# A change to a kernel

A Trainium2 kernel in Tile for eight cores. Each change is traced through the code before it is run; then its result is given, and at the end why.

## The inputs

From the reference program:

~~~python
kernel_name = 'mk_decoder_preln_d1_seqx_r4_de9f5f'
~~~

The reference program's inputs, by name, type and shape, before any split over the cores:

~~~text
x: bfloat16 [16, 128, 256]
ctx_512: bfloat16 [16, 128, 128]
L0_attn_Wq: bfloat16 [8, 16, 256, 64]
L0_attn_bq: bfloat16 [8, 16, 64]
L0_attn_Wk: bfloat16 [8, 16, 256, 64]
L0_attn_bk: bfloat16 [8, 16, 64]
L0_attn_Wv: bfloat16 [8, 16, 256, 64]
L0_attn_bv: bfloat16 [8, 16, 64]
L0_attn_Wo: bfloat16 [8, 1024, 256]
L0_attn_bo: bfloat16 [8, 256]
L0_attn_ln1_s: bfloat16 [8, 256]
L0_attn_ln1_b: bfloat16 [8, 256]
L0_attn_W1: bfloat16 [8, 256, 1024]
L0_attn_b1: bfloat16 [8, 1024]
L0_attn_W2: bfloat16 [8, 1024, 256]
L0_attn_b2: bfloat16 [8, 256]
L0_attn_ln2_s: bfloat16 [8, 256]
L0_attn_ln2_b: bfloat16 [8, 256]
L0_xattn_Wq: bfloat16 [256, 256]
L0_xattn_bq: bfloat16 [256]
L0_xattn_Wk: bfloat16 [128, 256]
L0_xattn_bk: bfloat16 [256]
L0_xattn_Wv: bfloat16 [128, 256]
L0_xattn_bv: bfloat16 [256]
L0_xattn_Wo: bfloat16 [256, 256]
L0_xattn_bo: bfloat16 [256]
L0_ffn_gate_w: bfloat16 [8, 256]
L0_ffn_shared_gate: bfloat16 [512, 256]
L0_ffn_shared_up: bfloat16 [512, 256]
L0_ffn_shared_down: bfloat16 [256, 512]
L0_ffn_r_gate: bfloat16 [8, 512, 256]
L0_ffn_r_up: bfloat16 [8, 512, 256]
L0_ffn_r_down: bfloat16 [8, 256, 512]
~~~

## The kernel

This version passes the check below.

~~~python
from contextlib import ExitStack
import concourse.bass as bass
import concourse.tile as tile
from concourse import mybir
from concourse.masks import make_identity
from concourse.kernels.custom_comms.mesh import tile_mesh_allgather_device
A = mybir.AluOpType
AF = mybir.ActivationFunctionType
F32 = mybir.dt.float32
BF = mybir.dt.bfloat16
X = mybir.AxisListType.X
NL = 8
LNEXP = "natural_log_exp_and_others"
GELU = "gelu_apprx_tanh_and_others"
SILU = "silu_and_others"
EXPT = "exp_and_others"
def input_shard_spec():
    s = ("core_a", "core_b", "hbm")
    return {"x": (s, None, None), "ctx_512": (s, None, None)}
def kernel(tc, ins, outs):
    nc = tc.nc
    ins = {k: v[:] for k, v in ins.items()}
    outs = [o[:] for o in outs]
    with (
        nc.allow_low_precision(reason="bf16 matmul operands"),
        tc.tile_pool(name="const", bufs=1) as cp,
        tc.tile_pool(name="wts", bufs=2) as wp,
        tc.tile_pool(name="act", bufs=2) as ap,
        tc.tile_pool(name="moe", bufs=1) as mp,
        ExitStack() as es,
        tc.manual_schedule(),
    ):
        body(tc, nc, ins, outs, cp, wp, ap, mp, es)
def body(tc, nc, ins, outs, cp, wp, ap, mp, es):
    V, S, G, T, D = nc.vector, nc.scalar, nc.gpsimd, nc.tensor, nc.sync
    P = {}
    def pools(k):
        if k:
            es.pop_all().close()
        if k:
            P["acc"] = es.enter_context(tc.tile_pool(name="ps3", bufs=1, space=bass.MemoryType.PSUM))
        P["ps"] = es.enter_context(tc.tile_pool(name=f"ps{k}", bufs=5 if k else 6, space=bass.MemoryType.PSUM))
        P["ps2"] = es.enter_context(tc.tile_pool(name=f"psb{k}", bufs=2, space=bass.MemoryType.PSUM))
    pools(0)
    def big():
        return P["ps"].tile([128, 512], F32, name="big")
    def small(shape, dt=F32):
        return P["ps2"].tile(shape, dt, name="sm")
    mm = T.matmul
    x0 = cp.tile([128, 2, 256], BF, name="x0")
    D.dma_start(x0[:], ins["x"].rearrange("b p d -> p b d"))
    brow = cp.tile([128, 1024], BF, name="brow")
    V.memset(brow[:], 1.0)
    brow2 = cp.tile([128, 1024], BF, name="brow2")
    V.memset(brow2[:], 1.0)
    rows = cp.tile([128, 128], BF, name="rows")
    V.memset(rows[:], 0.0)
    def load_wx(l, w, n):
        t = wp.tile([128, 2, 1024], BF, name=n)
        for kt in range(2):
            D.dma_start(t[:, kt, :].rearrange("p (h k) -> p h k", h=16),
                        ins["L0_attn_" + n][l, :, kt * 128:(kt + 1) * 128, :].rearrange("h p k -> p h k"))
        w[n] = t
    def load_w(l, w, part):
        if part == 0:
            load_wx(l, w, "Wk")
            load_wx(l, w, "Wq")
        elif part == 1:
            load_wx(l, w, "Wv")
            t = wp.tile([128, 8, 256], BF, name="Wo")
            D.dma_start(t[:], ins["L0_attn_Wo"][l].rearrange("(t p) n -> p t n", p=128))
            w["Wo"] = t
        else:
            t = wp.tile([128, 2, 1024], BF, name="W1")
            D.dma_start(t[:], ins["L0_attn_W1"][l].rearrange("(t p) n -> p t n", p=128))
            w["W1"] = t
            t = wp.tile([128, 8, 256], BF, name="W2")
            D.dma_start(t[:], ins["L0_attn_W2"][l].rearrange("(t p) n -> p t n", p=128))
            w["W2"] = t
            t = wp.tile([128, 4, 256], BF, name="lnb")
            for i, n in enumerate(("ln1_s", "ln1_b", "ln2_s", "ln2_b")):
                D.dma_start(t[:, i, :], ins["L0_attn_" + n][l:l + 1, :].broadcast_to([128, 256]))
            w["lnb"] = t
    W = {l: {} for l in range(NL)}
    D.dma_start(brow[0:8, :], ins["L0_attn_bk"].rearrange("l h k -> l (h k)"))
    D.dma_start(brow[16:24, :], ins["L0_attn_bq"].rearrange("l h k -> l (h k)"))
    load_w(0, W[0], 0)
    S.preload_act_table_set(LNEXP)
    D.dma_start(rows[0:64, :], ins["L0_attn_bv"].rearrange("l h k -> (l h k)").rearrange("(r c) -> r c", c=128))
    D.dma_start(brow2[32:40, 0:256], ins["L0_attn_bo"])
    D.dma_start(brow2[24:32, :], ins["L0_attn_b1"])
    D.dma_start(brow2[40:48, 0:256], ins["L0_attn_b2"])
    D.dma_start(brow2[48:49, 0:256], ins["L0_xattn_bo"].unsqueeze(0))
    load_w(0, W[0], 1)
    load_w(0, W[0], 2)
    ident = cp.tile([128, 128], BF, name="ident")
    make_identity(nc, ident[:])
    mhalf = cp.tile([128, 1], F32, name="mhalf")
    G.memset(mhalf[:], -0.5)
    onecol = cp.tile([128, 1], BF, name="onecol")
    G.memset(onecol[:], 1.0)
    selk = cp.tile([128, 8], BF, name="selk")
    G.tensor_tensor(selk[:], ident[:, 0:8], ident[:, 8:9].broadcast_to([128, 8]), A.add)
    def sel(r):
        return ident[:, r:r + 1].broadcast_to([128, 128])
    bvh = cp.tile([128, 64], F32, name="bvh")
    def stats(z, eps):
        st = ap.tile([128, 6], F32, name="st", bufs=4)
        V.bn_stats(st[:], z)
        mv = ap.tile([128, 2], F32, name="mv", bufs=6)
        V.bn_aggr(mv[:], st[:])
        ve = ap.tile([128, 1], F32, name="ve", bufs=4)
        G.tensor_scalar_add(ve[:], mv[:, 1:2], eps)
        rs = ap.tile([128, 1], F32, name="rs", bufs=6)
        G.tensor_tensor(rs[:], ve[:], mhalf[:], A.pow)
        return mv, rs
    def xhat(z, mv, rs):
        xh = ap.tile([128, 256], BF, name="xh", bufs=3)
        V.tensor_scalar(xh[:], z, mv[:, 0:1], rs[:], A.subtract, A.mult)
        return xh
    def tp(xh):
        pt = small([128, 2, 128], BF)
        for kt in range(2):
            T.transpose(pt[:, kt, :], xh[:, kt * 128:(kt + 1) * 128], ident[:])
        return pt
    def evac(pt):
        x = ap.tile([128, 2, 128], BF, name="xT", bufs=4)
        V.tensor_copy(x[:], pt[:])
        return x
    def ln_a(z, mv, w, lnb):
        t = ap.tile([128, 256], F32, name="lt", bufs=3)
        V.scalar_tensor_tensor(t[:], z, mv[:, 0:1], lnb[:, w, :], A.subtract, A.mult)
        return t
    def ln_b(t, rs, w, lnb):
        xh = ap.tile([128, 256], BF, name="xh", bufs=3)
        V.scalar_tensor_tensor(xh[:], t[:], rs[:], lnb[:, w + 1, :], A.mult, A.add)
        return xh
    def resid(t, rs, w, lnb):
        r1 = ap.tile([128, 256], F32, name="r1", bufs=2)
        G.tensor_scalar(r1[:], t[:], rs[:], None, A.mult)
        r3 = ap.tile([128, 256], F32, name="r3", bufs=4)
        G.tensor_add(r3[:], r1[:], lnb[:, w + 1, :])
        return r3
    xT, res = {}, {}
    s0 = [stats(x0[:, b, :], 1e-5) for b in range(2)]
    xh0 = [xhat(x0[:, b, :], *s0[b]) for b in range(2)]
    for b in range(2):
        pt = tp(xh0[b])
        xT[b] = evac(pt)
    for b in range(2):
        r = ap.tile([128, 256], F32, name="r3", bufs=4)
        G.tensor_scalar(r[:], x0[:, b, :], s0[b][0][:, 0:1], s0[b][1][:], A.subtract, A.mult)
        res[b] = r
    def pcols():
        pcol_ps = small([128, 128], BF)
        T.transpose(pcol_ps[:], rows[:], ident[:])
        V.tensor_scalar_mul(bvh[:], pcol_ps[:, 0:64], 0.5)
    pk, pq, stt = {}, {}, {0: {}, 1: {}}
    def prefK(b, l):
        ks = []
        for j in range(2):
            k = big()
            mm(k[:], selk[:, l:l + 1].broadcast_to([128, 128]), brow[:, j * 512:(j + 1) * 512], start=True, stop=False)
            ks.append(k)
        pk[b] = ks
    def prefF(r, br):
        qs = []
        for j in range(2):
            q = big()
            for f in range(4):
                fc = slice((j * 4 + f) * 128, (j * 4 + f + 1) * 128)
                mm(q[:, f * 128:(f + 1) * 128], br[:, fc], sel(r), start=(f == 0), stop=False)
            qs.append(q)
        return qs
    def mainK(b, l, j):
        for kt in range(2):
            mm(pk[b][j][:], xT[b][:, kt, :], W[l]["Wk"][:, kt, j * 512:(j + 1) * 512], start=False, stop=(kt == 1))
    def mainF(q, w, x, j):
        for f in range(4):
            fc = slice((j * 4 + f) * 128, (j * 4 + f + 1) * 128)
            for kt in range(2):
                mm(q[:, f * 128:(f + 1) * 128], w[:, kt, fc], x[:, kt, :], start=False, stop=(f == 3 and kt == 1))
    def zadd(b):
        z = ap.tile([128, 256], F32, name="z", bufs=4)
        V.tensor_add(z[:], stt[b]["g"][:], res[b][:])
        stt[b]["z"] = z
    extras = {}
    def run_extra(n, slot):
        for f in extras.get((n, slot), ()):
            f()
    def half(n):
        x, xl = n % 2, n // 2
        y, yl = (n - 1) % 2, (n - 1) // 2
        has_x, has_y = n < 2 * NL, n >= 1
        nx, nl = (n + 1) % 2, (n + 1) // 2
        has_n = n + 1 < 2 * NL
        d, w = stt[x], W[xl] if has_x else None
        dy, wy = stt[y], W[yl] if has_y else None
        if n % 2 == 0 and xl + 1 < NL:
            load_w(xl + 1, W[xl + 1], 0)
            load_w(xl + 1, W[xl + 1], 1)
            load_w(xl + 1, W[xl + 1], 2)
        run_extra(n, "dma")
        if has_x:
            es = []
            for j in range(2):
                mainK(x, xl, j)
                e = ap.tile([128, 512], F32, name="e")
                S.activation(e[:], pk[x][j][:], AF.Exp, bias=-1.0)
                es.append(e)
        if has_y:
            mv, rs = stats(dy["z"][:], 1e-6)
            lt = ln_a(dy["z"][:], mv, 0, wy["lnb"])
        if has_x:
            aqs, lqs = [], []
            for j in range(2):
                mainF(pq[x][j], w["Wq"], xT[x], j)
                aq = ap.tile([128, 512], BF, name="aq")
                S.activation(aq[:], pq[x][j][:], AF.Abs)
                aqs.append(aq)
            vs = []
            for j in range(2):
                v = big()
                for kt in range(2):
                    mm(v[:], xT[x][:, kt, :], w["Wv"][:, kt, j * 512:(j + 1) * 512], start=(kt == 0), stop=(kt == 1))
                vs.append(v)
            ph = ap.tile([128, 1024], BF, name="phi")
            pp = ap.tile([128, 1024], BF, name="pp")
            V.scalar_tensor_tensor(ph[:, 0:512], es[0][:], 1.0, pk[x][0][:], A.min, A.max)
        if has_y:
            xh = ln_b(lt, rs, 0, wy["lnb"])
            res[y] = resid(lt, rs, 0, wy["lnb"])
            pt = tp(xh)
        if has_x:
            V.scalar_tensor_tensor(ph[:, 512:1024], es[1][:], 1.0, pk[x][1][:], A.min, A.max)
            sm = small([128, 16])
            for f in range(8):
                mm(sm[:, f:f + 1], ph[:, f * 128:(f + 1) * 128], onecol[:], start=True, stop=True)
            for j in range(2):
                lq = ap.tile([128, 512], F32, name="lq")
                S.activation(lq[:], aqs[j][:], AF.Ln, bias=1.0)
                lqs.append(lq)
        def ppm(j):
            V.tensor_mul(pp[:, j * 512:(j + 1) * 512], ph[:, j * 512:(j + 1) * 512], vs[j][:])
        if has_x:
            ppm(0)
            sk = ap.tile([128, 8], F32, name="sk")
            V.tensor_scalar_max(sk[:], sm[:, 0:8], 1e-30)
        if has_y:
            xT[y] = evac(pt)
            hp = prefF(24 + yl, brow2)
        if has_x:
            lng = ap.tile([128, 8], F32, name="lng")
            S.activation(lng[:], sk[:], AF.Ln, scale=1e6)
            zs = []
            for j in range(2):
                z = ap.tile([128, 512], F32, name="zq", bufs=4)
                V.tensor_tensor(z[:], lqs[j][:], pq[x][j][:], A.min)
                zs.append(z)
                if j == 0:
                    ppm(1)
            S.preload_act_table_set(GELU)
        if has_y:
            h = ap.tile([128, 8, 128], BF, name="hT")
            for j in range(2):
                mainF(hp[j], wy["W1"], xT[y], j)
                S.activation(h[:, j * 4:(j + 1) * 4, :], hp[j][:].rearrange("p (a t) -> p a t", a=4), AF.Gelu_apprx_tanh)
        if n == 0:
            pcols()
        if has_x:
            z2 = []
            for j in range(2):
                t = ap.tile([128, 4, 128], F32, name="z2")
                G.tensor_tensor(t[:], zs[j][:].rearrange("p (a t) -> p a t", a=4),
                                lng[:, 4 * j:4 * j + 4].unsqueeze(2).broadcast_to([128, 4, 128]), A.add)
                z2.append(t)
            rk = ap.tile([128, 8], F32, name="rk")
            V.reciprocal(rk[:], sk[:])
            for f in range(8):
                mm(sm[:, 8 + f:9 + f], pp[:, f * 128:(f + 1) * 128], onecol[:], start=True, stop=True)
            c1 = ap.tile([128, 8], F32, name="c1")
            V.scalar_tensor_tensor(c1[:], sm[:, 8:16], 0.5, rk[:], A.mult, A.mult)
            ch = ap.tile([128, 8], F32, name="ch")
            V.tensor_add(ch[:], c1[:], bvh[:, xl * 8:(xl + 1) * 8])
        if has_y:
            y2 = small([128, 256])
            mm(y2[:], sel(40 + yl), brow2[:, 0:256], start=True, stop=False)
            for f in range(4):
                mm(y2[:], h[:, f, :], wy["W2"][:, f, :], start=False, stop=False)
            for f in range(4, 8):
                mm(y2[:], h[:, f, :], wy["W2"][:, f, :], start=False, stop=(f == 7))
        if has_x:
            att = ap.tile([128, 8, 128], BF, name="att")
            th0 = ap.tile([128, 4, 128], F32, name="th")
            S.activation(th0[:], z2[0][:], AF.Tanh, scale=0.5)
            if has_n:
                prefK(nx, nl)
            yo = small([128, 256])
            mm(yo[:], sel(32 + xl), brow2[:, 0:256], start=True, stop=False)
        if has_y:
            g = ap.tile([128, 256], F32, name="g", bufs=3)
            S.activation(g[:], y2[:], AF.Gelu_apprx_tanh)
            dy["g"] = g
        if has_x:
            th1 = ap.tile([128, 4, 128], F32, name="th")
            S.activation(th1[:], z2[1][:], AF.Tanh, scale=0.5)
            def attn(j, th):
                V.scalar_tensor_tensor(att[:, j * 4:(j + 1) * 4, :], th[:], 1.0,
                                       ch[:, j * 4:(j + 1) * 4].unsqueeze(2).broadcast_to([128, 4, 128]), A.add, A.mult)
                for f in range(4 * j, 4 * j + 4):
                    mm(yo[:], att[:, f, :], w["Wo"][:, f, :], start=False, stop=(f == 7))
            attn(0, th0)
        if has_y:
            zadd(y)
            z = dy["z"]
            mv, rs = stats(z[:], 1e-6)
        if has_x:
            attn(1, th1)
        if has_y:
            lt = ln_a(z[:], mv, 2, wy["lnb"])
        if has_x:
            g = ap.tile([128, 256], F32, name="g", bufs=3)
            S.activation(g[:], yo[:], AF.Gelu_apprx_tanh)
            d["g"] = g
            if has_n:
                S.preload_act_table_set(LNEXP)
                if not has_y:
                    pq[nx] = prefF(16 + nl, brow)
        if has_y:
            if yl < NL - 1:
                xh = ln_b(lt, rs, 2, wy["lnb"])
                pt = tp(xh)
                if has_n:
                    pq[nx] = prefF(16 + nl, brow)
            else:
                t = ap.tile([128, 256], F32, name="x1")
                V.scalar_tensor_tensor(t[:], lt[:], rs[:], x0b[y][:], A.mult, A.add)
                x1[y] = t
        if has_y and yl < NL - 1:
            xT[y] = evac(pt)
            res[y] = resid(lt, rs, 2, wy["lnb"])
        if has_x:
            zadd(x)
        run_extra(n, "end")
    kblk, vaug, XW = {}, {}, {}
    pc2 = cp.tile([128, 128], F32, name="pc2")
    identf = cp.tile([128, 128], F32, name="identf")
    prio = cp.tile([128, 8], F32, name="prio")
    nms = [cp.tile([128, 128], BF, name=f"nm{b}") for b in range(2)]
    scps = [cp.tile([128, 128], BF, name=f"scp{b}") for b in range(2)]
    hmask = cp.tile([128, 8], F32, name="hmask")
    rows2 = cp.tile([128, 128], BF, name="rows2")
    x0b, x1, x2 = {}, {}, {}
    def xdma():
        G.memset(rows2[:], 0.0)
        for i, n in enumerate(("bq", "bk", "bv")):
            D.dma_start(rows2[2 * i:2 * i + 2, :], ins["L0_xattn_" + n].rearrange("(r c) -> r c", c=128))
        for kt in range(2):
            D.dma_start(rows2[8 + 8 * kt:16 + 8 * kt, :], ins["L0_ffn_gate_w"][:, kt * 128:(kt + 1) * 128])
        for nm_, shp, src in (("ctx", [128, 2, 128], ins["ctx_512"].rearrange("b p d -> p b d")),
                              ("xwk", [128, 256], ins["L0_xattn_Wk"]),
                              ("xwv", [128, 256], ins["L0_xattn_Wv"]),
                              ("xwq", [128, 2, 256], ins["L0_xattn_Wq"].rearrange("(t p) n -> p t n", p=128)),
                              ("xwo", [128, 2, 256], ins["L0_xattn_Wo"].rearrange("(t p) n -> p t n", p=128))):
            t = cp.tile(shp, BF, name=nm_)
            D.dma_start(t[:], src)
            XW[nm_] = t
    def xmisc():
        hm1 = cp.tile([128, 8], F32, name="hm1")
        G.memset(hm1[:], 1.0)
        G.affine_select(out=hm1[:], in_=hm1[:], pattern=[[-16, 8]], compare_op=A.is_ge, fill=0.0, base=0, channel_multiplier=1)
        G.affine_select(out=hmask[:], in_=hm1[:], pattern=[[16, 8]], compare_op=A.is_ge, fill=0.0, base=15, channel_multiplier=-1)
        G.tensor_copy(identf[:], ident[:])
        for e in range(8):
            G.memset(prio[:, e:e + 1], float(8 - e))
        for b in range(2):
            G.memset(nms[b][:], 0.0)
            G.memset(scps[b][:], 0.0)
        p2 = small([128, 128], BF)
        T.transpose(p2[:], rows2[:], ident[:])
        V.tensor_copy(pc2[:], p2[:])
    cTs = {}
    def xctx(b):
        cps = small([128, 128], BF)
        T.transpose(cps[:], XW["ctx"][:, b, :], ident[:])
        cT = ap.tile([128, 128], BF, name="cT")
        V.tensor_copy(cT[:], cps[:])
        cTs[b] = cT
    def xk(b, t):
        kp = small([128, 128])
        mm(kp[:], XW["xwk"][:, t * 128:(t + 1) * 128], cTs[b][:], start=True, stop=True)
        kT = ap.tile([128, 128], F32, name="kT")
        V.tensor_scalar_add(kT[:], kp[:], pc2[:, 2 + t:3 + t])
        kb = cp.tile([128, 8, 128], BF, name=f"kblk{b}{t}")
        G.tensor_mul(kb[:], kT[:].unsqueeze(1).broadcast_to([128, 8, 128]), hmask[:].unsqueeze(2).broadcast_to([128, 8, 128]))
        kblk[b, t] = kb
    def xv(b):
        va = cp.tile([128, 16, 17], BF, name=f"vaug{b}")
        G.memset(va[:], 1.0)
        vp = small([128, 256])
        mm(vp[:], cTs[b][:], XW["xwv"][:], start=True, stop=True)
        V.tensor_copy(va[:, :, 0:16], vp[:].rearrange("p (h d) -> p h d", h=16))
        vaug[b] = va
    def mkx0b(b):
        t = ap.tile([128, 256], F32, name="x0b")
        G.tensor_add(t[:], W[NL - 1]["lnb"][:, 3, :], x0[:, b, :])
        x0b[b] = t
    EW = []
    def loadT(t, src, colsn):
        return [lambda kt=kt: D.dma_start_transpose(t[:, kt, :], src[:, kt * 128:(kt + 1) * 128]) for kt in range(colsn // 128)]
    hold = {}
    def expert_w(e):
        p = ("L0_ffn_shared_gate", "L0_ffn_shared_up", "L0_ffn_shared_down") if e == 0 else ("L0_ffn_r_gate", "L0_ffn_r_up", "L0_ffn_r_down")
        sg, su, sd = (ins[n] if e == 0 else ins[n][e - 1] for n in p)
        if e < 5:
            gu = mp.tile([128, 4, 512], BF, name=f"gu{e}")
            wd = mp.tile([128, 4, 256], BF, name=f"dd{e}")[:]
        else:
            gu = wp.tile([128, 4, 512], BF, name=("Wk", "Wq", "Wv", "Wo")[e - 5])
            if e % 2:
                hold["d"] = wp.tile([128, 8, 256], BF, name="W1" if e == 5 else "W2")
            wd = hold["d"][:, 0:4, :] if e % 2 else hold["d"][:, 4:8, :]
        wg, wu = gu[:, 0:2, :], gu[:, 2:4, :]
        EW.append((wg, wu, wd))
        return loadT(wg, sg, 256) + loadT(wu, su, 256) + loadT(wd, sd, 512)
    tq = []
    def early(k):
        def go():
            for _ in range(k):
                if not tq and len(EW) < 5:
                    tq.extend(expert_w(len(EW)))
                if tq:
                    tq.pop(0)()
        return go
    def late():
        for e in range(len(EW), 9):
            tq.extend(expert_w(e))
        while tq:
            tq.pop(0)()
    ex = extras
    ex[0, "dma"] = [xdma]
    for n in range(2, 14):
        ex[n, "dma"] = [early(4)]
    ex[14, "dma"] = [late]
    ex[2, "end"] = [xmisc]
    ex[3, "end"] = [lambda: xctx(0), lambda: xk(0, 0)]
    ex[4, "end"] = [lambda: xctx(1), lambda: xk(0, 1)]
    ex[5, "end"] = [lambda: xk(1, 0), lambda: xv(0)]
    ex[6, "end"] = [lambda: xk(1, 1), lambda: xv(1)]
    ex[14, "end"] = [lambda: mkx0b(0), lambda: mkx0b(1)]
    prefK(0, 0)
    pq[0] = prefF(16, brow)
    for n in range(2 * NL):
        half(n)
    pools(1)
    accs = P["acc"].tile([128, 2, 256], F32, name="acc")
    def warm(n):
        for _ in range(n):
            mm(accs[:].rearrange("p a d -> p (a d)"), ident[:], brow2[:, 0:512], start=True, stop=True)
    X_ = {0: {}, 1: {}}
    def xa0(b):
        X_[b]["st"] = stats(x1[b][:], 1e-5)
    def xa1a(b):
        X_[b]["xh"] = xhat(x1[b][:], *X_[b]["st"])
        X_[b]["pt"] = tp(X_[b]["xh"])
    def xa1b(b):
        s = X_[b]
        xq = evac(s["pt"])
        qp = small([128, 2, 128])
        for t in range(2):
            for kt in range(2):
                mm(qp[:, t, :], XW["xwq"][:, kt, t * 128:(t + 1) * 128], xq[:, kt, :], start=(kt == 0), stop=(kt == 1))
        s["qp"] = qp
    def xa1c(b):
        s = X_[b]
        qT = ap.tile([128, 2, 128], BF, name="qT")
        S.activation(qT[:, 1, :], s["qp"][:, 1, :], AF.Identity, bias=pc2[:, 1:2])
        V.tensor_scalar_add(qT[:, 0, :], s["qp"][:, 0, :], pc2[:, 0:1])
        s["qT"] = qT
        s["mx"] = ap.tile([128, 16], F32, name="mx")
    def xa2(b, t, js=(0, 1)):
        s = X_[b]
        for j in js:
            sc_ = big()
            mm(sc_[:], s["qT"][:, t, :], kblk[b, t][:, j * 4:(j + 1) * 4, :], start=True, stop=True)
            V.reduce_max(s["mx"][:, t * 8 + j * 4:t * 8 + j * 4 + 4], sc_[:].rearrange("p (h k) -> p h k", h=4), X)
    def xa2b(b):
        V.tensor_scalar_mul(nms[b][:, 16:32], X_[b]["mx"][:], -1.0)
    def xa2bp(b):
        np_ = small([128, 128], BF)
        T.transpose(np_[:], nms[b][:], ident[:])
        X_[b]["np"] = np_
    def xa2c(b):
        nmT = ap.tile([128, 128], BF, name="nmT")
        V.tensor_copy(nmT[:], X_[b]["np"][:])
        X_[b]["nmT"] = nmT
    def xa3g(b, g):
        s = X_[b]
        t, j = g // 2, g % 2
        sc_ = big()
        for h in range(4):
            o = sc_[:, h * 128:(h + 1) * 128]
            mm(o, kblk[b, t][:, j * 4 + h, :], s["qT"][:, t, :], start=True, stop=False)
            mm(o, sel(16 + g * 4 + h), s["nmT"][:], start=False, stop=True)
        pT = ap.tile([128, 512], BF, name="pT", bufs=4)
        S.activation(pT[:], sc_[:], AF.Exp, scale=0.25)
        s["pT", g] = pT
    def xa3v(b, g):
        s = X_[b]
        if g == 0:
            s["av"] = small([128, 16, 17])
        for h in range(4):
            mm(s["av"][:, g * 4 + h, :], s["pT", g][:, h * 128:(h + 1) * 128], vaug[b][:, g * 4 + h, :], start=True, stop=True)
    def xa4a(b):
        s = X_[b]
        av = s["av"]
        rsm = ap.tile([128, 16], F32, name="rsm")
        V.reciprocal(rsm[:], av[:, :, 16])
        o = ap.tile([128, 16, 16], BF, name="o")
        V.tensor_mul(o[:], av[:, :, 0:16], rsm[:].unsqueeze(2).broadcast_to([128, 16, 16]))
        s["o"] = o
    def xa4ap(b):
        s = X_[b]
        op = small([128, 2, 128], BF)
        for kt in range(2):
            T.transpose(op[:, kt, :], s["o"][:].rearrange("p h d -> p (h d)")[:, kt * 128:(kt + 1) * 128], ident[:])
        s["op"] = op
    def xa4b(b):
        s = X_[b]
        oT = ap.tile([128, 2, 128], BF, name="oT")
        S.activation(oT[:, 1, :], s["op"][:, 1, :], AF.Identity, bias=pc2[:, 5:6])
        V.tensor_scalar_add(oT[:, 0, :], s["op"][:, 0, :], pc2[:, 4:5])
        s["oT"] = oT
    def xa4bp(b):
        s = X_[b]
        y = small([128, 256])
        mm(y[:], sel(48), brow2[:, 0:256], start=True, stop=False)
        for kt in range(2):
            mm(y[:], s["oT"][:, kt, :], XW["xwo"][:, kt, :], start=False, stop=(kt == 1))
        s["yx"] = y
    def xa4c(b):
        s = X_[b]
        t2 = ap.tile([128, 256], F32, name="x2")
        V.tensor_add(t2[:], s["yx"][:], x1[b][:])
        x2[b] = t2
        s["st2"] = stats(t2[:], 1e-5)
    def rt1(b):
        s = X_[b]
        mv, rs = s["st2"]
        xn = ap.tile([128, 256], F32, name="xn")
        V.tensor_scalar(xn[:], x2[b][:], mv[:, 0:1], rs[:], A.subtract, A.mult)
        s["xn"] = xn
    def rt1p(b):
        s = X_[b]
        pf = small([128, 2, 128])
        for kt in range(2):
            T.transpose(pf[:, kt, :], s["xn"][:, kt * 128:(kt + 1) * 128], identf[:])
        s["pf"] = pf
    def rt1b(b):
        s = X_[b]
        pf = s["pf"]
        xb = ap.tile([128, 2, 128], BF, name="xb")
        S.copy(xb[:], pf[:])
        s["xb"] = xb
        xf = ap.tile([128, 2, 128], F32, name="xf")
        V.tensor_copy(xf[:], pf[:])
        s["xf"] = xf
    def rt1bp(b):
        s = X_[b]
        lg = small([128, 8])
        for kt in range(2):
            mm(lg[:], s["xf"][:, kt, :], pc2[:, 8 + 8 * kt:16 + 8 * kt], start=(kt == 0), stop=(kt == 1))
        s["lg"] = lg
    def rt2(b):
        s = X_[b]
        lg = s["lg"]
        m = ap.tile([128, 1], F32, name="m")
        V.reduce_max(m[:], lg[:], X)
        th = ap.tile([128, 1], F32, name="sth")
        S.activation(th[:], m[:], AF.Tanh, scale=0.5)
        eq = ap.tile([128, 8], F32, name="eq")
        V.scalar_tensor_tensor(eq[:], lg[:], m[:], prio[:], A.is_ge, A.mult)
        m2 = ap.tile([128, 1], F32, name="m2")
        V.reduce_max(m2[:], eq[:], X)
        sc = ap.tile([128, 1], F32, name="sc")
        V.tensor_scalar(sc[:], th[:], 0.5, 0.5, A.mult, A.add)
        V.tensor_scalar(scps[b][:, 0:8], eq[:], m2[:], sc[:], A.is_equal, A.mult)
    def rt2p(b):
        s = X_[b]
        sp = small([128, 128], BF)
        T.transpose(sp[:], scps[b][:], ident[:])
        s["sp"] = sp
    def rt2b(b):
        s = X_[b]
        scT = ap.tile([128, 128], BF, name="scT")
        V.tensor_copy(scT[:], s["sp"][:])
        s["xes"] = [wp.tile([128, 4, 2, 128], BF, name=("W1", "W2")[b] if q else ("Wq", "Wk")[b]) for q in range(2)]
        s["scT"] = scT
    def rt3p(b, q):
        s = X_[b]
        bc = big()
        for e in range(4):
            mm(bc[:, e * 128:(e + 1) * 128], sel(4 * q + e), s["scT"][:], start=True, stop=True)
        s["bc", q] = bc
    def rt3(b, q):
        s = X_[b]
        bc = s["bc", q]
        for kt in range(2):
            V.tensor_mul(s["xes"][q][:, :, kt, :], bc[:].rearrange("p (e t) -> p e t", e=4),
                         s["xb"][:, kt, :].unsqueeze(1).broadcast_to([128, 4, 128]))
    U = {}
    def m1(b, e, tanh=False):
        m1p(b, e, tanh)
        m1d(b, e, tanh)
    def m1p(b, e, tanh=False):
        s = X_[b]
        wg, wu, wd = EW[e]
        xe = s["xb"][:] if e == 0 else s["xes"][(e - 1) // 4][:, (e - 1) % 4, :, :]
        gp, up = big(), big()
        for o_, w_ in ((gp, wg), (up, wu)):
            for f in range(4):
                for kt in range(2):
                    mm(o_[:, f * 128:(f + 1) * 128], w_[:, kt, f * 128:(f + 1) * 128], xe[:, kt, :], start=(kt == 0), stop=(kt == 1))
        if tanh:
            sg = ap.tile([128, 512], F32, name="th")
            S.activation(sg[:], gp[:], AF.Tanh, scale=0.5)
        else:
            sg = ap.tile([128, 512], BF, name="sgl", bufs=3)
            S.activation(sg[:], gp[:], AF.Silu)
        U[b, e] = (sg, gp, up)
    def m1d(b, e, tanh=False):
        sg, gp, up = U[b, e]
        he = ap.tile([128, 512], BF, name="he", bufs=4)
        if tanh:
            s2 = ap.tile([128, 512], BF, name="sgl", bufs=3)
            V.scalar_tensor_tensor(s2[:], sg[:], 1.0, gp[:], A.add, A.mult)
            V.scalar_tensor_tensor(he[:], s2[:], 0.5, up[:], A.mult, A.mult)
        else:
            V.tensor_mul(he[:], sg[:], up[:])
        U[b, e] = he
    def m2_(b, e):
        wd = EW[e][2]
        for f in range(4):
            mm(accs[:, b, :], U[b, e][:, f * 128:(f + 1) * 128], wd[:, f, :], start=(e == 0 and f == 0), stop=(e == 8 and f == 3))
    def fin(b):
        mine = cp.tile([128, 256], BF, name=f"mine{b}")
        V.tensor_add(mine[:], accs[:, b, :], x2[b][:])
        every = cp.tile([128, 8, 256], BF, name=f"every{b}")
        tile_mesh_allgather_device(tc, every[:], mine[:], "R P F -> S P R F", replica_groups=[list(range(8))])
        D.dma_start(outs[0].rearrange("(r b) p d -> b p r d", b=2)[b], every[:])
    l = NL - 1
    w, d = W[l], stt[1]
    warm(8)
    xa0(0)
    mv, rs = stats(d["z"][:], 1e-6)
    lt = ln_a(d["z"][:], mv, 0, w["lnb"])
    xa1a(0)
    xh = ln_b(lt, rs, 0, w["lnb"])
    xa1b(0)
    pt = tp(xh)
    hp = prefF(24 + l, brow2)
    xT[1] = evac(pt)
    res[1] = resid(lt, rs, 0, w["lnb"])
    xa1c(0)
    h = ap.tile([128, 8, 128], BF, name="hT")
    xa2(0, 0)
    for j in range(2):
        mainF(hp[j], w["W1"], xT[1], j)
        S.activation(h[:, j * 4:(j + 1) * 4, :], hp[j][:].rearrange("p (a t) -> p a t", a=4), AF.Gelu_apprx_tanh)
        if j == 0:
            xa2(0, 1)
    y2 = small([128, 256])
    mm(y2[:], sel(40 + l), brow2[:, 0:256], start=True, stop=False)
    for f in range(8):
        mm(y2[:], h[:, f, :], w["W2"][:, f, :], start=False, stop=(f == 7))
    g = ap.tile([128, 256], F32, name="g", bufs=3)
    S.activation(g[:], y2[:], AF.Gelu_apprx_tanh)
    d["g"] = g
    S.preload_act_table_set(EXPT)
    xa2b(0)
    xa2bp(0)
    xa2c(0)
    zadd(1)
    z = d["z"]
    mv, rs = stats(z[:], 1e-6)
    lt = ln_a(z[:], mv, 2, w["lnb"])
    xa3g(0, 0)
    xa3g(0, 1)
    xa3g(0, 2)
    xa3v(0, 0)
    xa3g(0, 3)
    xa3v(0, 1)
    warm(1)
    xa3v(0, 2)
    warm(1)
    xa3v(0, 3)
    t = ap.tile([128, 256], F32, name="x1")
    V.scalar_tensor_tensor(t[:], lt[:], rs[:], x0b[1][:], A.mult, A.add)
    x1[1] = t
    xa0(1)
    xa4a(0)
    warm(3)
    xa4ap(0)
    xa1a(1)
    xa4b(0)
    xa4bp(0)
    xa1b(1)
    xa4c(0)
    xa1c(1)
    warm(2)
    xa2(1, 0, (0,))
    rt1(0)
    warm(4)
    rt1p(0)
    xa2(1, 0, (1,))
    rt1b(0)
    xa2(1, 1)
    warm(3)
    rt1bp(0)
    rt2(0)
    m1p(0, 0, True)
    xa2b(1)
    rt2p(0)
    xa2bp(1)
    rt2b(0)
    xa2c(1)
    m1d(0, 0, True)
    rt3p(0, 0)
    xa3g(1, 0)
    rt3(0, 0)
    rt3p(0, 1)
    xa3g(1, 1)
    m1p(0, 1, True)
    rt3(0, 1)
    xa3v(1, 0)
    m1d(0, 1, True)
    xa3g(1, 2)
    xa3v(1, 1)
    m2_(0, 0)
    xa3g(1, 3)
    S.preload_act_table_set(SILU)
    m1p(0, 2)
    xa3v(1, 2)
    xa3v(1, 3)
    xa4a(1)
    m1d(0, 2)
    steps = [
        (lambda: xa4ap(1), lambda: xa4b(1)),
        (lambda: xa4bp(1), lambda: xa4c(1)),
        (None, lambda: rt1(1)),
        (lambda: rt1p(1), lambda: rt1b(1)),
        (lambda: rt1bp(1), lambda: rt2(1)),
        (lambda: rt2p(1), lambda: rt2b(1)),
        (lambda: rt3p(1, 0), lambda: rt3(1, 0)),
        (lambda: rt3p(1, 1), lambda: rt3(1, 1)),
    ]
    units = [(0, e) for e in range(3, 9)] + [(1, e) for e in range(9)]
    pend = [(0, 1), (0, 2)]
    for k, u in enumerate(units):
        if k < len(steps):
            for f in steps[k]:
                if f:
                    f()
        m1(*u)
        pend.append(u)
        if len(pend) > 2:
            v = pend.pop(0)
            m2_(*v)
            if v == (0, 8):
                fin(0)
    for v in pend:
        m2_(*v)
    fin(1)
~~~

## The check

Each version is built for the chip and then run in the instruction-level simulator with its race detector on. The run must end, and the outputs must be finite and agree with the reference within bounds. A version can fail by a data race, a semaphore race, a deadlock, NaN or inf, wrong values, a read of memory that it has not written, or a refusal by the build. The simulator fills memory that was never written with NaN and refuses most reads of bytes that still belong to an earlier tile. Tile gives a tile its slot at its first write; tiles of one tag take their slots in the order in which the code first writes them, while other ready work may be reordered; a deadlock over slots is found when the kernel is built. The race detector takes semaphore waits and drains, with what follows from them, as order. Queue order serves between TensorE's matmuls and transposes, except in the row-tile case below; on another engine it does not order a compute instruction's write after an earlier compute instruction's read, whatever the distance. It also counts as data races, when nothing orders them, two engines on one PSUM bank and 32-partition quadrant, reads included; two matmuls from different row tiles of one tiling mode into one bank and quadrant; and two Pool instructions in which different Q7 cores both read or both write the same 16 partitions, the cores being counted from each operand's start partition. A wait on an engine's compute instruction covers its earlier compute instructions. Most reads of SBUF or PSUM bytes last written under another tensor's name are refused, padding included.

## Change 1, to the kernel above

~~~diff
--- before.py
+++ after.py
@@ -212,18 +212,19 @@
             mv, rs = stats(dy["z"][:], 1e-6)
             lt = ln_a(dy["z"][:], mv, 0, wy["lnb"])
         if has_x:
-            aqs, lqs = [], []
+            aq = ap.tile([128, 1024], BF, name="aq")
             for j in range(2):
                 mainF(pq[x][j], w["Wq"], xT[x], j)
-                aq = ap.tile([128, 512], BF, name="aq")
-                S.activation(aq[:], pq[x][j][:], AF.Abs)
-                aqs.append(aq)
+                S.activation(aq[:, j * 512:(j + 1) * 512], pq[x][j][:], AF.Abs)
             vs = []
-            for j in range(2):
-                v = big()
-                for kt in range(2):
-                    mm(v[:], xT[x][:, kt, :], w["Wv"][:, kt, j * 512:(j + 1) * 512], start=(kt == 0), stop=(kt == 1))
-                vs.append(v)
+            def mainV():
+                for j in range(2):
+                    v = big()
+                    for kt in range(2):
+                        mm(v[:], xT[x][:, kt, :], w["Wv"][:, kt, j * 512:(j + 1) * 512], start=(kt == 0), stop=(kt == 1))
+                    vs.append(v)
+            if has_y:
+                mainV()
             ph = ap.tile([128, 1024], BF, name="phi")
             pp = ap.tile([128, 1024], BF, name="pp")
             V.scalar_tensor_tensor(ph[:, 0:512], es[0][:], 1.0, pk[x][0][:], A.min, A.max)
@@ -236,14 +237,15 @@
             sm = small([128, 16])
             for f in range(8):
                 mm(sm[:, f:f + 1], ph[:, f * 128:(f + 1) * 128], onecol[:], start=True, stop=True)
-            for j in range(2):
-                lq = ap.tile([128, 512], F32, name="lq")
-                S.activation(lq[:], aqs[j][:], AF.Ln, bias=1.0)
-                lqs.append(lq)
+            lq = ap.tile([128, 1024], F32, name="lq")
+            S.activation(lq[:], aq[:], AF.Ln, bias=1.0)
+            if not has_y:
+                mainV()
         def ppm(j):
             V.tensor_mul(pp[:, j * 512:(j + 1) * 512], ph[:, j * 512:(j + 1) * 512], vs[j][:])
         if has_x:
-            ppm(0)
+            if has_y:
+                ppm(0)
             sk = ap.tile([128, 8], F32, name="sk")
             V.tensor_scalar_max(sk[:], sm[:, 0:8], 1e-30)
         if has_y:
@@ -255,16 +257,21 @@
             zs = []
             for j in range(2):
                 z = ap.tile([128, 512], F32, name="zq", bufs=4)
-                V.tensor_tensor(z[:], lqs[j][:], pq[x][j][:], A.min)
+                V.tensor_tensor(z[:], lq[:, j * 512:(j + 1) * 512], pq[x][j][:], A.min)
                 zs.append(z)
-                if j == 0:
+                if j == 0 and has_y:
                     ppm(1)
+            if not has_y:
+                ppm(0)
+                ppm(1)
             S.preload_act_table_set(GELU)
         if has_y:
             h = ap.tile([128, 8, 128], BF, name="hT")
             for j in range(2):
                 mainF(hp[j], wy["W1"], xT[y], j)
-                S.activation(h[:, j * 4:(j + 1) * 4, :], hp[j][:].rearrange("p (a t) -> p a t", a=4), AF.Gelu_apprx_tanh)
+                for i in range(2):
+                    S.activation(h[:, j * 4 + 2 * i:j * 4 + 2 * i + 2, :],
+                                 hp[j][:].rearrange("p (a t) -> p a t", a=4)[:, 2 * i:2 * i + 2, :], AF.Gelu_apprx_tanh)
         if n == 0:
             pcols()
         if has_x:
~~~

### Trace

1. Hunks in order.
 - Hunk 1a: the two `aq` tiles `[128, 512]` BF become one `[128, 1024]` BF tile, whose halves are written by `Abs`.
 - Hunk 1b: the V projection moves into `mainV()`. It is called in the old place when `has_y`, and later otherwise (n = 0 only). It touches tag `big`, six PSUM slots.
 - Hunk 2: the two `lq` tiles `[128, 512]` F32 become one `[128, 1024]` F32 tile, filled by one `Ln`. For n = 0, `mainV()` runs after it. `ppm(0)` is guarded by `has_y`.
 - Hunk 3: `z` reads slices of `lq`. For n = 0 both `ppm` calls follow both `zq` writes.
 - Hunk 4: each Gelu over `hp[j]` is split into two calls of 2 × 128 columns.

2. Names and closures. `mainV` reads `xT`, `x`, `w` and `vs`, all bound before the call. `v` is now local to it, and nobody else reads it. `aqs` and `lqs` have no reader left: `S.activation(lq[:], aq[:], AF.Ln, bias=1.0)` and `lq[:, j * 512:(j + 1) * 512]` replaced them. This closes.

3. Written before read? `aq` columns 0..511 come from j = 0 and 512..1023 from j = 1, both before the `Ln`. `lq` is written whole before either slice is read by `V.tensor_tensor`. The ScalarE read of `aq` after ScalarE writes is a dependency for which Tile emits the wait. The `Ln` covers 1024 SBUF elements per partition, far below the 64K free-size limit. The operands are legal.

4. PSUM slots, n = 0. `prefK(0, 0)` writes big tiles 1, 2. `prefF(16, brow)` writes 3, 4. `mainV` writes 5, 6. The pool has six, so no wait is needed. Could the late `mainV` let another big tile go first? The next writers are `prefK(nx, nl)` (7, 8) and `prefF(16 + nl, brow)` (9, 10), both later in the text. Tiles 7, 8 reuse `pk[0]`, last read by the two `ph` instructions. Tiles 9, 10 reuse `pq[0]`, last read by the two `z` instructions. All those reads precede them and wait on nothing later. No cycle appears.

5. PE order, n = 0: mainK, mainF, eight `sm` columns, mainV, then the `pcols` transpose, then `sm[:, 8 + f]`. The `sm` columns wait for `ph`, which needs `es` and `pk` only. `mainV` waits for the `Wv` load only. `ppm(0)` and `ppm(1)` follow on VectorE, and the `pp` matmuls follow them. `pp` is complete before its read.

6. Middle trip, n = 5. `mainV` stands where the old loop stood, `ppm(0)` comes before `sk`, and `ppm(1)` follows z for j = 0. The order of big tiles is vs, hp, pk, pq, eight per half over six slots, as before. Does the single `Ln` create a cycle? It needs both `Abs` results, which were already issued before either old `Ln`. The first `z` now waits for the whole of `lq`, a delay only. The last trip, n = 15, has no `prefK` or `prefF(16...)`.

7. Gelu split. `[:, 2 * i:2 * i + 2, :]` of the `a = 4` view covers a = 0,1 and then 2,3. The destination is `j * 4 + 2 * i` to `+2`. For j = 1, i = 1 that is 6..7. All eight blocks of `hT` are written. Both calls read one bank on ScalarE after `mainF(hp[j])` has finished. Values are unchanged.

8. SBUF space. All four SBUF pools stay open together. `aq` grows from 2 × 1024 to 2 × 2048 bytes (+2048), `lq` from 2 × 2048 to 2 × 4096 (+4096): 6144 bytes more per partition. Does it still fit? The total is needed in bytes, each tile rounded up to 32.
 - `const`: x0 1024, brow and brow2 4096, rows 256, ident 256, mhalf/onecol/selk 96, bvh 256, pc2 and identf 1024, prio/hmask/hm1 96, nm and scp 1024, rows2 256, ctx/xwk/xwv/xwq/xwo 3584, four kblk 8192, two vaug 1088, two mine 1024, two every 8192. Sum 30464.
 - `wts`: (6 × 4096 + 2048) × 2 = 53248. The later `gu`, `hold["d"]` and `xes` tiles reuse these tags at no larger size.
 - `moe`: 5 × 4096 + 5 × 2048 = 30720.

9. `act`, first part:
 - st 128, mv 192, ve 128, rs 192, xh 1536, xT 2048, lt 3072, r1 2048, r3 4096, z 4096: 17536.
 - e 4096, aq 4096, phi 4096, pp 4096, lq 8192: 42112.
 - sk and lng 128, zq 8192, hT 4096, z2 4096, rk/c1/ch 192: 58816.
 - att 4096, th 4096, g 3072, x1 2048: 72128.

10. `act`, rest:
 - cT 512, kT 1024, x0b 2048, qT 1024, mx 128, nmT 512, pT 4096, rsm 128: 81600.
 - o 1024, oT 1024, x2 2048, xn 2048, xb 1024, xf 2048: 90816.
 - m/sth/eq/m2/sc 320, scT 512, sgl 3072, he 4096: 98816.

11. Total: 30464 + 53248 + 30720 + 98816 = 213248 bytes. The Trainium skill's SBUF page gives 224 KiB active less 16 KiB of descriptor scratch, about 208 KiB, which is 212992. The new total is 256 bytes over. Before the change it was 207104, with 5888 bytes spare, and the growth of 6144 exceeds that.

12. How firm is the excess? Without the 32-byte rounding the small tiles give back: 74 in const; st 32, mv 144, ve 112, rs 168; m/sth/m2/sc 224. That is 754 bytes and would leave 212494, just under. The pool does pad its tiles, so the rounded figure stands. Anything that `make_identity`, the activation constants or the allgather helper allocate in SBUF would add to it; their lines are not printed.

13. Weighing: order, slots, coverage and values all close. What stands is the SBUF sum, 213248 against 212992, met at build time before anything runs. The margin is thin and rests on padding and on the exact scratch size. The forecast is a build refusal for lack of space.

Verdict before the run: the build refuses it (chance of passing: 20 in 100).

### Result

The version was refused by the build.

~~~text
ValueError: Not enough space for pool "moe" with 30 kb per partition, max_allocated=0 in MemoryType.SB. There was 29.59375 kb per partition left
Pool allocated at kernel.py:35
~~~

## Trying a fix

Step 11 found it. The message gives pool "moe" 30 kb (30720 bytes) against 29.59375 kb (30304) left: 416 short, where the step had 256; unprinted constants likely take the other 160. One buffer each for `aq` and `lq` returns 2048 + 4096 bytes and keeps both merges.

~~~diff
--- before.py
+++ after.py
@@ -213,5 +213,5 @@
             lt = ln_a(dy["z"][:], mv, 0, wy["lnb"])
         if has_x:
-            aq = ap.tile([128, 1024], BF, name="aq")
+            aq = ap.tile([128, 1024], BF, name="aq", bufs=1)
             for j in range(2):
                 mainF(pq[x][j], w["Wq"], xT[x], j)
@@ -238,5 +238,5 @@
             for f in range(8):
                 mm(sm[:, f:f + 1], ph[:, f * 128:(f + 1) * 128], onecol[:], start=True, stop=True)
-            lq = ap.tile([128, 1024], F32, name="lq")
+            lq = ap.tile([128, 1024], F32, name="lq", bufs=1)
             S.activation(lq[:], aq[:], AF.Ln, bias=1.0)
             if not has_y:
~~~

The SBUF total returns to that of the version that passed, 5728 bytes below the limit. The new risk is reuse in every half: `Abs` waits for the previous `Ln`, and `Ln` for the previous two `z` reads. All of these stand earlier in the code, and the two half-width tiles over two buffers were already reused once per half. No slot cycle appears. A fault hidden behind the refusal is the remaining risk. Chance of passing: 93 in 100.

The patched version passed the check.

The run confirms that the pools now fit and that the kernel with all hunks together passes; no hunk was tested alone, and the patched version was not run on a chip. The patch cures the fault and keeps both merges. It gives up the second slots of `aq` and `lq`, 6144 bytes for a shortage of 416. "unprinted constants likely take the other 160" is a guess at lines not printed.

## Why change 1 failed

The deciding rule is that all pools open together must fit the partition, each tag counted as its padded tile times its slots. The Trainium skill's SBUF page gives the size, and the message the true remainder, which lies a little lower. Before the change the kernel needed 207104 bytes, and the half-width `aq` and `lq` tiles, two per half over two slots each, kept it 5728 below what was available.

On a chip. The build refuses this version, so no program exists and nothing reaches a chip.

The trace in hindsight. The forecast was right, and by the true cause. Steps 8 to 11 decided it; their pool sums recount exactly to 213248.

Step 11 subtracts rightly from 212992, but its "256 bytes over" understates the shortage: the message gives 30720 − 30304 = 416. Its "5888 bytes spare" was really 5728. Both differ by 160 because the step takes 212992 as wholly free when 212832 was.

Step 12 left open whether unprinted code allocates SBUF. The padded figures plus 160 bytes held elsewhere fit the message; without padding the holder would need 914. The result does not say who holds them.

Steps 2 to 7 recount well on slots, order and values. The refused version never ran, but the patched version did, with the same hunks and single slots for `aq` and `lq`, and it passed.

To carry over. When tiles are widened in a nearly full kernel, multiply the growth of each tag by its slots and add up all open SBUF pools in padded bytes. Treat the 208 KiB as an upper limit, since unprinted allocations can take a little of it.
